# A change to a kernel

A Trainium2 kernel in raw Bass. Each change is traced through the code before it is run; then its result is given, and at the end why.

## The inputs

The reference program's inputs, by name, type and shape:

~~~text
x: float32 [1, 256, 256, 128]
L0_conv_mask: float32 [1, 256, 256]
L0_conv_ln_w: float32 [128]
L0_conv_ln_b: float32 [128]
L0_conv_w_tri: float32 [128, 4]
L0_conv_w_q: float32 [128, 128]
L0_conv_w_k: float32 [128, 128]
L0_conv_w_v: float32 [128, 128]
L0_conv_w_g: float32 [128, 128]
L0_conv_b_g: float32 [128]
L0_conv_w_o: float32 [128, 128]
L0_conv_b_o: float32 [128]
L1_conv_in_proj_w: float32 [512, 128]
L1_conv_conv_w: float32 [256, 1, 3, 3]
L1_conv_conv_b: float32 [256]
L1_conv_x_proj_w: float32 [4, 40, 256]
L1_conv_dt_projs_w: float32 [4, 256, 8]
L1_conv_dt_projs_b: float32 [4, 256]
L1_conv_A_logs: float32 [1024, 16]
L1_conv_Ds: float32 [1024]
L1_conv_ln_w: float32 [256]
L1_conv_ln_b: float32 [256]
L1_conv_out_proj_w: float32 [128, 256]
~~~

## The kernel

This version passes the check below. Parts that the changes do not touch are left out, as marked.

~~~python
from contextlib import ExitStack
import concourse.bass as bass
from concourse import mybir
P = 128
ALU = mybir.AluOpType
ACT = mybir.ActivationFunctionType
F32 = mybir.dt.float32
BF16 = mybir.dt.bfloat16
def wait(eng, sem, value):
    if not (isinstance(value, int) and value <= 0):
        eng.wait_ge(sem, value)
def turns(n, h, more=0):
    return (n - h) * 8 + 16 * more
def layer0(nc, T, N):
    HD, NH = 32, 4
    NT = N // P
# ... lines 17 to 20 left out
    with ExitStack() as ctx:
        def sb(name, shape, dt=F32):
            return ctx.enter_context(nc.sbuf_tensor(name, shape, dt))
# ... lines 24 to 34 left out
        with ExitStack() as c:
            CH, TOK = 2 * N // P, P
            xin = c.enter_context(nc.sbuf_tensor("xin", [P, 2, TOK, P], F32))
            st = c.enter_context(nc.sbuf_tensor("gst", [P, 32, CH, 6], F32))
            mvg = c.enter_context(nc.sbuf_tensor("mvg", [P, 32, 2], F32))
# ... lines 40 to 49 left out
            with nc.Block() as block:
                @block.sync
                def _(sp):
                    for k in range(CH):
                        wait(sp, s_red, k - 1)
# ... lines 55 to 61 left out
                def _(dve):
                    nc.vector.memset(mean_w[:], 1.0 / P)
                    nc.vector.memset(eps0[:], 1e-5)
                    for k in range(CH):
                        dve.wait_ge(s_x[k % 2], turns(k, k % 2, 1))
                        for gr in range(32):
                            last = nc.vector.bn_stats(st[:, gr, k], xin[:, k % 2, :, 4 * gr:4 * gr + 4])
                        last.then_inc(s_red, 1)
                    dve.wait_ge(s_red, CH)
                    for gr in range(32):
                        last = nc.vector.bn_aggr(mvg[:, gr], st[:, gr])
                    last.then_inc(s_v, 1)
# ... lines 74 to 78 left out
                    nc.vector.tensor_tensor(dev[:], dev[:], dev[:], ALU.mult).then_inc(s_v, 1)
# ... lines 80 to 95 left out
        with ExitStack() as c:
# ... lines 97 to 100 left out
            xh = c.enter_context(nc.sbuf_tensor("xh", [P, BUFS, W2, P], F32))
            bs = c.enter_context(nc.sbuf_tensor("bs", [P, BUFS, W2, 6], F32))
            mv0 = c.enter_context(nc.sbuf_tensor("mv0", [P, BUFS, W2, 2], F32))
            sd = c.enter_context(nc.sbuf_tensor("sd", [P, BUFS, W2], F32))
# ... lines 105 to 110 left out
            pt = c.enter_context(nc.psum_tensor("pt", [P, 2, 512], F32))
# ... lines 112 to 142 left out
            with nc.Block() as block:
                @block.sync
                def _(sp):
                    sp.dma_start(wtri[:], T["w_tri"], allow_slow_non_contiguous=True).then_inc(s_w, 16)
                    sp.dma_start(mk[:], T["mask"][0].rearrange("(a p) n -> p a n", p=P)).then_inc(s_w, 16)
                    def load(n, h):
                        wait(sp, s_gn, n * 2 - 7)
                        src = x_rows[bass.ds(2 * n, 2)] if not isinstance(n, int) else x_rows[2 * n:2 * n + 2]
                        sp.dma_start(xt[:, h], src.rearrange("r (a p) c -> p (r a) c", p=P)).then_inc(s_x[h], 16)
                    def store_xn(n, h):
                        sp.wait_ge(s_xo, n + 1)
                        sp.dma_start(xnT[n] if isinstance(n, int) else xnT[bass.ds(n, 1)].rearrange("o p t -> (o p) t"), xo[:, h]).then_inc(s_so[h], 16)
# ... lines 155 to 176 left out
                def _(pool):
                    def turn(n, h, stages):
# ... lines 179 to 181 left out
                        wait(pool, s_t, n - 3)
                        nc.gpsimd.tensor_tensor(xh[:, h], xt[:, h], gmx[:].unsqueeze(1).to_broadcast([P, W2, P]), ALU.subtract).then_inc(s_gn, 1)
                        pool.wait_ge(s_gn, n * 2 + 1)
                        nc.gpsimd.tensor_tensor(xh[:, h], xh[:, h], grx[:].unsqueeze(1).to_broadcast([P, W2, P]), ALU.mult).then_inc(s_gn, 1)
                    pairs(pool, turn)
                @block.vector
                def _(dve):
                    dve.wait_ge(s_w, 32)
                    nc.vector.tensor_scalar(mk[:], mk[:], 1.0, 1e9, ALU.subtract, ALU.mult).then_inc(s_m, 1)
# ... lines 191 to 200 left out
                    def turn(t, h, stages):
                        m = (h - 1) % BUFS
                        if "new" in stages:
                            dve.wait_ge(s_gn, t * 2 + 2)
                            for a in range(W2):
                                last = nc.vector.bn_stats(bs[:, h, a], xh[:, h, a])
                            last.then_inc(s_bn, 1)
# ... lines 208 to 210 left out
                        if "new" in stages:
                            dve.wait_ge(s_bn, t * 2 + 1)
                            nc.vector.memset(held0[:], 0.0)
                            for a in range(W2):
                                last = nc.vector.bn_aggr(mv0[:, h, a], bs[:, h, a])
                            last.then_inc(s_bn, 1)
                        if "mid" in stages:
                            dve.wait_ge(s_rc, t)
                            for a in range(W2):
                                last = nc.vector.tensor_scalar(xh[:, m, a], xh[:, m, a], mv0[:, m, a, 0:1], sd[:, m, a:a + 1],
                                                               ALU.subtract, ALU.mult)
                            last.then_inc(s_ln, 1)
                    pairs(dve, turn)
                @block.scalar
                def _(act):
                    def turn(t, h, stages):
# ... lines 227 to 229 left out
                        if "end" in stages:
                            n, e = t - 2, (h - 2) % BUFS
                            act.wait_ge(s_b, n + 1)
                            wait(act, s_st[e], dmas(n, e))
                            nc.scalar.copy(tr[:, e], pb[:, h % 2]).then_inc(s_tr, 1)
                        if "mid" in stages:
                            n, m = t - 1, (h - 1) % BUFS
                            act.wait_ge(s_t, n + 1)
                            wait(act, s_so[m], dmas(n, m))
# ... lines 239 to 241 left out
                def _(pe):
                    pe.wait_ge(s_w, 32)
                    def turn(t, h, stages):
                        if "end" in stages:
                            pe.wait_ge(s_xo, t - 1)
                            wait(pe, s_tr, t - 3)
                            pe.matmul(pb[:, h % 2], wtri[:], xo[:, (h - 2) % BUFS], start=True, stop=True).then_inc(s_b, 1)
                        if "mid" in stages:
                            m = (h - 1) % BUFS
                            pe.wait_ge(s_ln, t)
                            wait(pe, s_xo, t - 2)
                            for a in range(W2):
                                mm = pe.transpose(pt[:, m % 2, a * P:(a + 1) * P], xh[:, m, a], ident0[:])
                            mm.then_inc(s_t, 1)
                    pairs(pe, turn)
        with ExitStack() as c:
            def sc(name, shape, dt=F32):
                return c.enter_context(nc.sbuf_tensor(name, shape, dt))
            def sem(name):
                return c.enter_context(nc.semaphore(name))
# ... lines 262 to 287 left out
            banks = c.enter_context(nc.psum_tensor("banks", [P, 8, 512], F32))
# ... lines 289 to 321 left out
            with nc.Block() as block:
                @block.sync
                def _(sp):
# ... lines 325 to 329 left out
                    sp.dma_start(bg[:], T["b_g"].partition_broadcast(P)).then_inc(s_w, 16)
# ... lines 331 to 338 left out
                    def turn(r, h, stages):
                        if isinstance(r, int) and r == 0:
                            load_row(0, 0)
                        if "new" in stages and not (isinstance(r, int) and r == N - 1):
                            wait(sp, s_sc, r * NH)
# ... lines 344 to 353 left out
                def _(pe):
                    pe.wait_ge(s_w, 16 * 8)
                    pe.wait_ge(s_ini, 1)
                    def project(r, h):
                        pe.wait_ge(s_xn[h], turns(r, h, 1))
                        wait(pe, s_qe, r)
                        for k in range(2):
                            mm = pe.matmul(ps_qk[:, k * N:(k + 1) * N], wqk[:, k], xn[:, h], start=True, stop=True)
                        mm.then_inc(s_qk, 1)
                        wait(pe, s_ve, r * 2)
                        for a in range(NT):
                            mm = pe.matmul(ps_vg[:, a * 256:(a + 1) * 256], xn[:, h, a * P:(a + 1) * P],
                                           wvg[:].rearrange("p k c -> p (k c)"), start=True, stop=True)
                        mm.then_inc(s_vg, 1)
                    def turned(r, h):
                        for d in range(NH):
                            pe.wait_ge(s_ex, r * NH + (d + 1))
                            for k in range(NT):
                                for a in range(NT):
                                    mm = pe.transpose(banks[:, 2 + d, (k * NT + a) * P:(k * NT + a + 1) * P],
                                                      ss[:, h, d, a, k * P:(k + 1) * P], ident0[:])
                            mm.then_inc(s_tf, 1)
                    def sums(r, h, d):
                        if d == 0:
                            wait(pe, s_gs, r)
                            pe.wait_ge(s_ve, r * 2 + 1)
                        pe.wait_ge(s_ta if d % 2 else s_tv, r * 2 + (d // 2 + 1))
                        for k in range(NT):
                            mm = pe.matmul(ps_o[HD * d:HD * d + HD, 0:N], vv[:, h, k, HD * d:HD * d + HD], pT[:, d, k],
                                           start=(k == 0), stop=(k == NT - 1))
                        if d == NH - 1:
                            mm.then_inc(s_o, 1)
                    def scores(r, h, d):
# ... lines 387 to 389 left out
                        wait(pe, s_ta if d % 2 else s_tv, r * 2 + (d // 2 - 1))
                        for a in range(NT):
# ... lines 392 to 394 left out
                            mm = pe.matmul(dst, ones3[HD * d:HD * d + 3], mrow[HD * d:HD * d + 3, h], start=False, stop=True)
                        mm.then_inc(s_sc, 1)
                    def turn_factors(r):
                        pe.wait_ge(s_dn, r * 2 + 2)
                        wait(pe, s_xe, r - 1)
                        for a in range(NT):
                            mm = pe.transpose(ps_x[:, a * P:(a + 1) * P], den[:, a].rearrange("p h d -> p (h d)"), ident0[:])
                        mm.then_inc(s_gt, 1)
                    def output(r, h):
                        pe.wait_ge(s_gs, r + 1)
                        pe.wait_ge(s_xr[h], turns(r, h, 1))
                        pe.wait_ge(s_fc, min(r + 2, N) if isinstance(r, int) else r + 2)
                        wait(pe, s_xe, r)
                        for a in range(NT):
                            dst = ps_x[:, N + a * P:N + (a + 1) * P]
                            pe.matmul(dst, wo0[:], goT[:, h, a * P:(a + 1) * P], start=True, stop=False)
                            mm = pe.matmul(dst, xr[:, h, a], ident0[:], start=False, stop=True)
                        mm.then_inc(s_xf, 1)
# ... lines 413 to 432 left out
                def _(act):
                    def turn(r, h, stages):
                        if "new" in stages:
                            act.wait_ge(s_qk, r + 1)
                            wait(act, s_sc, r * NH - NH)
# ... lines 438 to 441 left out
                        if "mid" in stages:
                            for d in (1, 3):
                                act.wait_ge(s_tf, r * NH + (d + 1 - NH))
                                wait(act, s_o, r - 1)
                                nc.scalar.copy(pT[:, d].rearrange("p k n -> p (k n)"), banks[:, 2 + d]).then_inc(s_ta, 1)
                        for d in range(NH):
                            if "mid" in stages and d == 1:
                                act.wait_ge(s_gt, r)
                                wait(act, s_gs, r - 1)
                                nc.scalar.copy(fT[:], ps_x[:, 0:N]).then_inc(s_fc, 1)
                            if "new" in stages:
                                act.wait_ge(s_nm, r * NH + (d + 1))
                                for a in range(NT):
                                    last = nc.scalar.activation(ss[:, h, d, a], ss[:, h, d, a], ACT.Exp, bias=nmx[:, h, d, a:a + 1],
                                                                accum_out=se[:, h, a, d:d + 1])
                                last.then_inc(s_ex, 1)
                        if "end" in stages:
                            act.wait_ge(s_xf, r - 1)
                            wait(act, s_out[h], turns(r - 2, h))
                            wait(act, s_bn, r - 3)
# ... lines 462 to 466 left out
                def _(dve):
# ... lines 468 to 470 left out
                    def factors(r, h):
                        dve.wait_ge(s_ex, r * NH + NH)
                        dve.wait_ge(s_ge, r + 1)
                        wait(dve, s_gt, r)
                        nc.vector.scalar_tensor_tensor(out=den[:].rearrange("p a h d -> p (a h) d"),
                                                       in0=ge[:, h].rearrange("p a (h d) -> p (a h) d", h=NH), scalar=1.0,
                                                       in1=se[:, h].rearrange("p a h -> p (a h)").unsqueeze(2).to_broadcast([P, NT * NH, HD]),
                                                       op0=ALU.add, op1=ALU.mult).then_inc(s_dn, 1)
                        dve.wait_ge(s_dn, r * 2 + 1)
                        nc.vector.reciprocal(den[:], den[:]).then_inc(s_dn, 1)
                    def gated(r, h):
                        dve.wait_ge(s_o, r + 1)
                        dve.wait_ge(s_fc, r + 1)
                        wait(dve, s_xf, r - 1)
                        nc.vector.tensor_tensor(goT[:, h], ps_o[:, 0:N], fT[:], ALU.mult).then_inc(s_gs, 1)
                    def turn(r, h, stages):
                        if "new" in stages:
# ... lines 488 to 490 left out
                            nc.vector.tensor_tensor(ge[:, h], vg[:, :, 1], bg[:].unsqueeze(1).to_broadcast([P, NT, P]), ALU.add).then_inc(s_ve, 1)
                        if "mid" in stages:
                            for d in (0, 2):
                                dve.wait_ge(s_tf, r * NH + (d + 1 - NH))
                                wait(dve, s_o, r - 1)
                                nc.vector.tensor_copy(pT[:, d].rearrange("p k n -> p (k n)"), banks[:, 2 + d]).then_inc(s_tv, 1)
                            factors(r - 1, 1 - h)
                        if "new" in stages:
                            for d in range(NH):
                                dve.wait_ge(s_sc, r * NH + (d + 1))
                                nc.vector.memset(held1[:, NH * h + d:NH * h + d + 1], 0.0)
                                for a in range(NT):
                                    last = nc.vector.tensor_tensor_reduce(ss[:, h, d, a], banks[:, 2 + d, a * N:(a + 1) * N], tri[:, a, d],
                                                                          1.0, -3.0e38, ALU.add, ALU.max, mx[:, h, d, a:a + 1])
                                last.then_inc(s_sm, 1)
# ... lines 506 to 515 left out
                    def minus(r, h, d):
                        dve.wait_ge(s_sm, r * NH + (d + 1))
                        nc.vector.tensor_scalar(nmx[:, h, d], mx[:, h, d], -1.0, None, ALU.mult).then_inc(s_nm, 1)
# ... lines 519 to 526 left out
                    nc.vector.tensor_tensor(dv[:], dv[:], dv[:], ALU.mult).then_inc(s_f, 1)
# ... lines 528 to 532 left out
        with ExitStack() as c:
# ... lines 534 to 549 left out
            with nc.Block() as block:
                @block.sync
                def _(sp):
# ... lines 553 to 555 left out
                    def step(k, h):
                        wait(sp, s_n, k - 1)
# ... lines 558 to 569 left out
                def _(dve):
# ... lines 571 to 573 left out
                    def step(k, h):
                        dve.wait_ge(s_x[h], turns(k, h, 1))
                        wait(dve, s_o[h], turns(k, h))
                        nc.vector.tensor_scalar(xb[:, h, :, 1:N + 1], xa[:, h], gm[:], gs[:], ALU.subtract, ALU.mult).then_inc(s_n, 1)
                    chunks(dve, step)
def layer1(nc, T, H, W):
    NB_ROW = W // 32
    NB = (H // 16) * NB_ROW
    KS = (0, 2, 1, 3)
# ... lines 583 to 588 stand in the diff
        def sem(name):
            return ctx.enter_context(nc.semaphore(name))
        dA = ctx.enter_context(nc.psum_tensor("dA", [P, 2, 2, 512], F32))
        yps = ctx.enter_context(nc.psum_tensor("yps", [P, 4, 256], F32))
        cps = ctx.enter_context(nc.psum_tensor("cps", [P, 512], F32))
        misc = ctx.enter_context(nc.psum_tensor("misc", [P, 512], F32))
# ... lines 595 to 597 left out
        selc = sb("selc", [96, NST, P], BF16)
# ... lines 599 to 605 left out
        aneg = sb("aneg", [P, 4, 2, NST])
# ... lines 607 to 614 left out
        xc = sb("xc", [P, 2, 4, P])
        xcT = sb("xcT", [P, 4, 2 * P])
        xs = sb("xs", [P, 2, 2, 512])
        xdbl = sb("xdbl", [104, 2, 512])
        part = sb("part", [96, 2, 512], BF16)
# ... lines 620 to 634 stand in the diff
        rstd = sb("rstd", [P, 4])
        held = sb("held", [P, 1])
        g = sb("g", [P, 2, 512])
        x1 = sb("x1", [P, 2, 8, 32])
        x1w = sb("x1w", [P, 512])
        outt = sb("outt", [P, 4, P])
        bscr = nc.dram_tensor("l1_bscr", [2, NST, 512], F32, kind="Internal").ap()
        with ExitStack() as c2:
            def sb2(name, shape, dt=F32):
# ... lines 644 to 654 stand in the diff
            s_ld2 = c2.enter_context(nc.semaphore("s_ld2"))
            s_zero = c2.enter_context(nc.semaphore("s_zero1"))
            s_v = c2.enter_context(nc.semaphore("s_v1"))
            s_scaled = c2.enter_context(nc.semaphore("s_scaled"))
            s_tp = c2.enter_context(nc.semaphore("s_tp1"))
            s_cp = c2.enter_context(nc.semaphore("s_cp1"))
            s_a = c2.enter_context(nc.semaphore("s_a1"))
            with nc.Block() as block:
                @block.sync
                def _(sp):
                    loads = [
# ... lines 666 to 668 left out
                        (xpw, T["x_proj_w"].rearrange("k c d -> c k d")),
# ... lines 670 to 678 left out
                        (selF, T["selc"]),
# ... lines 680 to 687 left out
                    sp.wait_ge(s_ld2, 16 * 8)
                @block.vector
                def _(dve):
                    nc.vector.memset(dpw, 0.0).then_inc(s_zero, 1)
# ... lines 692 to 698 stand in the diff
                    for f in range(2):
                        for t in range(9):
                            last = nc.vector.tensor_scalar(tmpw[:, f * 9 + t], win[:, f], cw[:, f, t:t + 1], None, ALU.mult)
                    last.then_inc(s_scaled, 1)
                    nc.vector.tensor_copy(selc[:], selF)
# ... lines 704 to 708 left out
                    nc.vector.tensor_scalar(nident[:], ident[0:96, 0:96], -1.0, None, ALU.mult)
                    dve.wait_ge(s_v, 4)
                    for f in range(2):
                        nc.vector.tensor_scalar(dsd[:, f], ident[:], dsum[:, f:f + 1], None, ALU.mult)
                    dve.wait_ge(s_a, 1)
                    nc.vector.tensor_scalar(aneg[:], a4[:], -1.0, None, ALU.mult)
# ... lines 715 to 745 left out
                def _(pe):
# ... lines 747 to 750 left out
                    srcs = [tmpw[:, t] for t in range(18)] + [win[:, 2], win[:, 3]]
                    srcs += [xpw[:, k, f * P:(f + 1) * P] for k in range(4) for f in range(2)]
# ... lines 753 to 761 left out
        s_inp = sem("s_inp")
        s_scan = sem("s_scan")
        s_hc = sem("s_hc")
        s_cb = sem("s_cb")
        s_y = sem("s_y")
        s_yout = sem("s_yout")
        s_bst = sem("s_bst")
        s_bld = sem("s_bld")
        s_soft = sem("s_soft")
        s_dt = sem("s_dt")
        s_dtu = sem("s_dtu")
        s_mf = sem("s_mf")
        s_me = sem("s_me")
        s_xg = sem("s_xg")
        s_x1 = sem("s_x1")
# ... lines 777 to 787 left out
        JOBS = {}
        for q in range(4):
            kind = "pre" if q == 3 else "own"
            JOBS[XPROJ[q]] = (kind, "xproj", (q + 1) % 4)
            JOBS[XPROJ[q] + 1] = (kind, "split", (q + 1) % 4, 1)
            JOBS[XPROJ[q] + 2] = (kind, "split", (q + 1) % 4, 2)
            JOBS[DT0[q]] = (kind, "dt", (q + 1) % 4, 0)
            JOBS[DT1[q]] = (kind, "dt", (q + 1) % 4, 1)
        for q, u in enumerate((5, 6)):
            JOBS[u] = ("post", "unpermute", q)
        for q, u in enumerate((12, 13)):
            JOBS[u] = ("post", "turn_back", q)
        JOBS[OUT_AT] = ("post", "out", 0)
        for f, u in enumerate((21, 22)):
            JOBS[u] = ("own", "gate", f)
        TAPS = ((0, 2, 4, 6, 8, 9), (0, 1, 3, 5, 7, 8, 9))
        for f, u in enumerate((24, 29)):
            for t in range(len(TAPS[f]) - 1):
                JOBS[u + t] = ("pre", "conv", f, t)
        for q, u in enumerate((41, 42)):
# ... lines 808 to 814 stand in the diff
            return [JOBS[u] for u in sorted(JOBS) if JOBS[u][0] in kinds and fills(JOBS[u])]
        PRE = order(("pre",))
        FIRST, FULL = order(("pre", "own")), order(("pre", "own", "post"))
        LAST = order(("own", "post"))
        POST = order(("post",))
        class Phase:
            def __init__(self, kinds, jobs, b, before):
                self.kinds, self.jobs, self.b, self.before = kinds, jobs, b, before
            def misc(self, job):
                return self.before + self.jobs.index(job) + 1
            def has(self, job):
                return job is not None and job[0] in self.kinds
# ... lines 827 to 836 left out
        PRO = Phase(("pre",), PRE, -1, 0)
        pre_slots = [u for u in sorted(JOBS) if JOBS[u][0] == "pre"]
        post_slots = [u for u in sorted(JOBS) if JOBS[u][0] == "post"]
# ... lines 840 to 842 left out
        def row0(b):
            return b // NB_ROW * 8 if not isinstance(b, int) else (b // NB_ROW) * 8
        def col0(b):
            return b % NB_ROW * 32
        with nc.Block() as block:
            @block.sync
            def _(sp):
                def load_xg(b):
                    for s in range(2):
                        for q in range(2):
                            sp.dma_start(xg[:, s, 5 * q:5 * q + 5, :],
                                         xgp[:, bass.ds(row0(b) + (s * (H // 2) + 5 * q), 5), bass.ds(col0(b), 34)]).then_inc(s_xg, 16)
# ... lines 855 to 870 stand in the diff
                            dst = outd[0, bass.ds(row0(b) + s * (H // 2), 8), bass.ds(col0(b) + 8 * w, 8), :]
# ... lines 872 to 893 stand in the diff
                store(NB - 1)
                sp.wait_ge(s_ot, 16 * 8 * NB + 16)
            @block.tensor
            def _(pe):
                def job(ph, j, b):
# ... lines 899 to 901 left out
                    else:
                        n = ph.misc(j if fills(j) else ("pre", "conv", j[2], len(TAPS[j[2]]) - 2)) - 1
                        if not (isinstance(n, int) and n == 0):
                            pe.wait_ge(s_me, n)
                    if what == "conv":
# ... lines 907 to 909 left out
                        for t in range(TAPS[f][slot], TAPS[f][slot + 1]):
                            dy, dx = t // 3, t % 3
                            mm = pe.matmul(misc[:, :], wconv[:, f, t], xg[:, :, dy:dy + 8, dx:dx + 32],
                                           start=(t == 0), stop=(t == 8))
                        if t == 8:
                            mm.then_inc(s_mf, 1)
                    elif what == "to_pixels":
                        q = j[2]
                        pe.wait_ge(s_silu, b + 1)
                        for p in range(2):
                            for f in range(2):
                                mm = pe.transpose(misc[:, (2 * p + f) * P:(2 * p + f + 1) * P], xc[:, f, 2 * q + p], ident[:])
                        mm.then_inc(s_mf, 1)
                    elif what == "permute":
                        p = j[2]
                        for f in range(2):
                            mm = pe.matmul(misc[:, f * 256:f * 256 + 256], xcT[:, p, f * P:(f + 1) * P], pfwd[:], start=True, stop=True)
                        mm.then_inc(s_mf, 1)
                    elif what == "xproj":
                        step = j[2]
                        for f in range(2):
                            mm = pe.matmul(misc[0:104, :], wx[:, KS[step], f], xs[:, KS[step] % 2, f],
                                           start=(f == 0), stop=(f == 1))
                        mm.then_inc(s_mf, 1)
# ... lines 934 to 941 left out
                    elif what == "unpermute":
                        q = j[2]
                        pe.wait_ge(s_yout, b * 4 + 4)
                        for p in range(2):
                            for o in range(2):
                                mm = pe.matmul(misc[:, p * 256:p * 256 + 256], pbwd[:, o], yT[:, 2 * q + p, o * 256:o * 256 + 256],
                                               start=(o == 0), stop=(o == 1))
                        mm.then_inc(s_mf, 1)
                    elif what == "turn_back":
# ... lines 951 to 953 left out
                        for f in range(2):
                            for p in range(2):
                                mm = pe.transpose(misc[:, (2 * f + p) * P:(2 * f + p + 1) * P], yp[:, 2 * q + p, f * P:(f + 1) * P], ident[:])
                        mm.then_inc(s_mf, 1)
                    elif what == "out":
                        pe.wait_ge(s_g, b + 1)
                        pe.wait_ge(s_x1w, b + 1)
                        for p in range(4):
# ... lines 962 to 964 left out
                            mm = pe.matmul(dst, x1w[:, p * P:(p + 1) * P], ident[:], start=False, stop=True)
                        mm.then_inc(s_mf, 1)
                def spread_c(ph, u):
                    step = u // NST
                    if u % NST == 0:
                        pe.wait_ge(s_me, ph.misc(("own" if step else "pre", "split", step, 2)))
                    pe.matmul(cps[:, :], selc[:, u % NST], part[:, u // NST % 2], start=True, stop=True).then_inc(s_cb, 1)
                for u in pre_slots:
                    job(PRO, JOBS[u], 0)
                spread_c(PRO, 0)
                def body(ph):
                    b = ph.b
                    last = "pre" not in ph.kinds
                    for u in range(UN):
                        pe.wait_ge(s_hc, b * UN + (u + 1))
                        if u + 1 < UN:
                            spread_c(ph, u + 1)
                        elif not last:
                            spread_c(ph, 0)
                        first = u % 32 == 0
                        for p in range(4):
# ... lines 986 to 992 stand in the diff
                        if u in DS_AT:
                            p = DS_AT.index(u)
                            for f in range(2):
                                pe.matmul(yps[:, p, f * P:(f + 1) * P], xs[:, 0, f, p * P:(p + 1) * P], dsd[:, f],
                                          start=False, stop=False, skip_group_check=True)
                        j = JOBS.get(u)
                        if ph.has(j):
                            job(ph, j, {"pre": b + 1, "own": b, "post": b - 1}[j[0]])
                n = phases(pe, body)
                for u in post_slots:
                    job(Phase(("post",), POST, NB, n), JOBS[u], NB - 1)
            @block.scalar
            def _(act):
                def take(ph, j, b):
# ... lines 1007 to 1014 left out
                    elif what == "gate":
                        wait(act, s_g, b)
                        nc.scalar.copy(sz[:, j[2]].rearrange("p w (r x) -> p r w x", x=8),
                                       misc[:].rearrange("p (r w x) -> p r w x", w=4, x=8)).then_inc(s_me, 1)
                    elif what == "permute":
                        p = j[2]
                        wait(act, s_dtu, b * 4)
                        nc.scalar.copy(xs[:, :, :, p * P:(p + 1) * P].rearrange("p o f l -> p f o l"),
                                       misc[:].rearrange("p (f o l) -> p f o l", f=2, o=2)).then_inc(s_me, 1)
                    elif what == "xproj":
                        n = b * 4 + j[2]
                        wait(act, s_bst, n * 16 - 16)
                        nc.scalar.copy(xdbl[:, j[2] % 2], misc[0:104, :])
                        wait(act, s_cb, n * NST - NST)
                        nc.scalar.copy(part[:, j[2] % 2], misc[0:96, :]).then_inc(s_me, 1)
                    elif what == "split":
                        for r in range(32 * j[3], 96, 32):
                            last = nc.scalar.copy(part[r:r + 32, j[2] % 2], misc[r:r + 32, :])
                        last.then_inc(s_me, 1)
                    elif what == "dt":
# ... lines 1035 to 1037 left out
                        wait(act, s_dt, n)
                        if f == 0:
                            wait(act, s_dtu, n - 1)
# ... lines 1041 to 1052 left out
                def silus(ph, conv, gate):
                    nc.scalar.preload_act_table(ACT.Silu)
                    act.wait_ge(s_me, ph.misc(("pre", "conv", 1, len(TAPS[1]) - 2) if conv else ("own", "gate", 1)))
                    if gate:
                        last = nc.scalar.activation(sz[:], sz[:], ACT.Silu)
                    if conv:
                        last = nc.scalar.activation(xc[:], xc[:], ACT.Silu)
                    last.then_inc(s_silu, 1)
# ... lines 1061 to 1068 left out
                    nc.scalar.activation(rstd[:], mv[:, :, 1], ACT.Ln, bias=epsc[:]).then_inc(s_rs, 1)
                    act.wait_ge(s_rs, b * 2 + 1)
                    nc.scalar.activation(rstd[:], rstd[:], ACT.Exp, scale=-0.5).then_inc(s_rs, 1)
                def decay(v, b):
                    step, st = v // NST, v % NST
# ... lines 1074 to 1083 stand in the diff
                        last = nc.scalar.activation(out[:, f, :, lo:hi],
                                                    dtv[:, step % 2, f].rearrange("p (s l) -> p s l", l=P)[:, :, lo:hi],
                                                    ACT.Exp, scale=aneg[:, KS[step], f, st:st + 1])
                    last.then_inc(s_dec, 1)
                def residual(b):
# ... lines 1089 to 1091 left out
                def order_out(o, b):
                    act.wait_ge(s_y, b * UN + 32 * (o + 1))
                    for h in range(2):
                        nc.scalar.copy(yT[:, 2 * h:2 * h + 2, 256 * o:256 * o + 256],
                                       yps[:, 2 * h:2 * h + 2]).then_inc(s_yout, 1)
                nc.scalar.preload_act_table_set(TABLES)
                for u in pre_slots:
# ... lines 1099 to 1124 stand in the diff
                end = Phase(("post",), POST, NB, n)
                order_out(1, NB - 1)
                for u in post_slots:
                    take(end, JOBS[u], NB - 1)
                    if JOBS[u] == ("post", "unpermute", 1):
# ... lines 1130 to 1132 left out
            def _(dve):
# ... lines 1134 to 1139 left out
                        dve.wait_ge(s_ot, b * 128 + 16)
                        nc.vector.tensor_copy(outt[:], misc[:].rearrange("p (w c) -> p w c", w=4)).then_inc(s_me, 1)
                def scan(v, b):
                    step = v // NST
                    dve.wait_ge(s_dec, b * UN + (v + 1))
# ... lines 1145 to 1158 stand in the diff
                    n = b * 4 + step
                    dve.wait_ge(s_soft, n * 2 + 2)
                    nc.vector.tensor_tensor(dtv[:, step % 2], vab[:], dtv[:, step % 2], ALU.add).then_inc(s_dt, 1)
                def ln_stats(ph, b):
                    dve.wait_ge(s_me, ph.misc(("post", "unpermute", 1)))
                    for p in range(4):
                        last = nc.vector.bn_stats(bst[:, p], yp[:, p])
                    last.then_inc(s_stat, 1)
                    dve.wait_ge(s_stat, b * 2 + 1)
                    nc.vector.memset(held[:], 0.0)
                    for p in range(4):
                        last = nc.vector.bn_aggr(mv[:, p], bst[:, p])
                    last.then_inc(s_stat, 1)
                def ln_apply(b):
                    dve.wait_ge(s_rs, b * 2 + 2)
                    for p in range(4):
                        last = nc.vector.tensor_scalar(yp[:, p], yp[:, p], mv[:, p, 0:1], rstd[:, p:p + 1],
                                                       ALU.subtract, ALU.mult)
                    last.then_inc(s_ln, 1)
# ... lines 1178 to 1181 left out
                def body(ph):
                    b = ph.b
                    last = "pre" not in ph.kinds
                    for u in range(UN):
                        if u + 1 < UN:
                            scan(u + 1, b)
                        elif not last:
                            scan(0, b + 1)
                        times_c(u, b)
                        j = JOBS.get(u - 2 if u == OUT_AT + 2 else u - 1)
                        if ph.has(j) and u != OUT_AT + 1:
                            take(ph, j, {"pre": b + 1, "own": b, "post": b - 1}[j[0]])
                        for q in range(4):
                            if u == DT_AT[q] and not (q == 3 and last):
                                dt_of((q + 1) % 4, b + 1 if q == 3 else b)
                        if "post" in ph.kinds and u == LN_AT:
                            ln_stats(ph, b - 1)
                        if "post" in ph.kinds and u == LN_AT + 2:
                            ln_apply(b - 1)
                n = phases(dve, body)
                end = Phase(("post",), POST, NB, n)
                ln_stats(end, NB - 1)
                ln_apply(NB - 1)
# ... lines 1205 to 1220 stand in the diff
                def gated(ph, b):
                    pool.wait_ge(s_me, ph.misc(("post", "turn_back", 1)))
                    nc.gpsimd.tensor_tensor(g[:], g[:], sz[:].rearrange("p f w c -> p f (w c)"), ALU.mult).then_inc(s_g, 1)
                dtu_of(0, 0)
                for v in range(3):
                    inputs(v, 0)
                def body(ph):
                    b = ph.b
                    last = "pre" not in ph.kinds
                    for u in range(UN):
                        if u + 3 < UN:
                            inputs(u + 3, b)
                        elif not last:
                            inputs(u + 3 - UN, b + 1)
                        for q in range(4):
                            at = ((q + 1) % 4, b + 1 if q == 3 else b)
                            if q == 3 and last:
# ... lines 1238 to 1280 left out
def kernel(**inputs):
# ... lines 1282 to 1291 left out
    N = inputs["x"].shape[1]
# ... lines 1293 to 1295 left out
~~~

## The check

Each version is built for the chip and then run in the instruction-level simulator with its race detector on. The run must end, and the outputs must be finite and agree with the reference within bounds. A version can fail by a data race, a semaphore race, a deadlock, NaN or inf, wrong values, a read of memory that it has not written, or a refusal by the build. The simulator fills memory that was never written with NaN and refuses most reads of bytes that still belong to an earlier tile.

## Change 1, to the kernel above

~~~diff
--- before.py
+++ after.py
@@ -583,6 +583,7 @@
     TABLES = "natural_log_exp_and_others"
     NST = 16
     UN = 4 * NST
+    HB = 2
     with ExitStack() as ctx:
         def sb(name, shape, dt=F32):
             return ctx.enter_context(nc.sbuf_tensor(name, shape, dt))
@@ -620,15 +621,12 @@
         vab = sb("vab", [P, 2, 512])
         dtv = sb("dtv", [P, 2, 2, 512])
         dtu = sb("dtu", [P, 2, 2, 512])
-        bb = sb("bb", [P, 2, NST, 512])
+        bb = sb("bb", [P, 4, 4, 512])
         dbu = sb("dbu", [P, 4, 2, 512])
-        dA2 = sb("dA2", [P, 2, 2, 512])
         hst = sb("hst", [P, 4, 1024])
-        hc = sb("hc", [P, 2, 1024])
+        hc = sb("hc", [P, HB, 1024])
         sz = sb("sz", [P, 2, 4, P])
         yT = sb("yT", [P, 4, 512])
-        def dec(v):
-            return dA[:, v % 4] if v % 4 < 2 else dA2[:, v % 4 - 2]
         yp = xcT
         bst = sb("bst", [P, 4, 6])
         mv = sb("mv", [P, 4, 2])
@@ -644,11 +642,12 @@
                 return c2.enter_context(nc.sbuf_tensor(name, shape, dt))
             win = xs.rearrange("p a b c -> p (a b c)")[:, 0:512].rearrange("p (t c) -> p t c", t=4)
             cw = sb2("cw", [P, 2, 9])
-            tmpw = bb[:, 0].rearrange("p a b -> p (a b)")[:, 0:18 * P].rearrange("p (t c) -> p t c", c=P)
-            xpw = bb[0:40, 1].rearrange("p a b -> p (a b)")[:, 0:1024].rearrange("p (k d) -> p k d", k=4)
+            bbf = bb.rearrange("p q a b -> p (q a b)")
+            tmpw = bbf[:, 0:18 * P].rearrange("p (t c) -> p t c", c=P)
+            xpw = bbf[0:40, 18 * P:18 * P + 1024].rearrange("p (k d) -> p k d", k=4)
             dpw = dbu.rearrange("p a b c -> p (a b c)")[:, 0:8 * 104].rearrange("p (k f r) -> p k f r", k=4, f=2)
             opw = hst.rearrange("p a b -> p (a b)")[:, 0:256]
-            selF = bb[0:96, 1].rearrange("p a b -> p (a b)")[:, 1024:1024 + NST * P].rearrange("p (k d) -> p k d", k=NST)
+            selF = bbf[0:96, 18 * P + 1024:18 * P + 1024 + NST * P].rearrange("p (k d) -> p k d", k=NST)
             dsr = sb2("dsr", [P, 4, 2])
             a4 = sb2("a4", [P, 4, 2, NST])
             s_ld = c2.enter_context(nc.semaphore("s_ld1"))
@@ -692,7 +691,6 @@
                     nc.vector.memset(wx[:], 0.0).then_inc(s_v, 1)
                     nc.vector.memset(zeros[:], 0.0)
                     nc.vector.memset(dA[:], 0.0)
-                    nc.vector.memset(dA2[:], 0.0)
                     nc.vector.memset(epsc[:], 1e-5)
                     dve.wait_ge(s_ld, 16 * 14)
                     dve.wait_ge(s_v, 1)
@@ -808,7 +806,7 @@
             JOBS[u] = ("pre", "to_pixels", q)
         for p, u in enumerate((43, 44, 45, 46)):
             JOBS[u] = ("pre", "permute", p)
-        DS_AT, LN_AT, GATED_AT, SILU_AT = (7, 8, 9, 10), 8, 15, 35
+        DS_AT, LN_AT, GATED_AT, SILU_AT = (7, 8, 9, 10), 8, 15, 37
         def fills(job):
             return not (job[1] == "conv" and job[3] < len(TAPS[job[2]]) - 2)
         def order(kinds):
@@ -855,16 +853,18 @@
                 def load_x1(b):
                     for s in range(2):
                         sp.dma_start(x1[:, s], x1d[:, bass.ds(row0(b) + s * (H // 2), 8), bass.ds(col0(b), 32)]).then_inc(s_x1, 16)
-                def send_b(ph, step, b):
+                def write_b(ph, step, b):
                     n = b * 4 + step
                     sp.wait_ge(s_me, ph.misc(("own" if step else "pre", "xproj", step)))
                     if not (isinstance(n, int) and n < 2):
-                        sp.wait_ge(s_bld, 16 * n - 16)
+                        sp.wait_ge(s_bld, 64 * n - 64)
                     sp.dma_start(bscr[step % 2], xdbl[16:32, step % 2, :]).then_inc(s_bst, 16)
                     sp.wait_ge(s_bst, n * 16 + 16)
-                    if not (isinstance(n, int) and n < 2):
-                        sp.wait_ge(s_inp, n * 16 - 16)
-                    sp.dma_start(bb[:, step % 2], bscr[step % 2].partition_broadcast(P)).then_inc(s_bld, 16)
+                def load_b(q, b):
+                    step = q // 4
+                    if not (isinstance(b, int) and b * UN + 4 * q < 16):
+                        sp.wait_ge(s_inp, b * UN + (4 * q - 12))
+                    sp.dma_start(bb[:, q % 4], bscr[step % 2, 4 * (q % 4):4 * (q % 4) + 4].partition_broadcast(P)).then_inc(s_bld, 16)
                 def store(b):
                     for s in range(2):
                         for w in range(4):
@@ -872,22 +872,33 @@
                             sp.dma_start(dst, outt[64 * s:64 * s + 64, w, :]).then_inc(s_ot, 16)
                 sp.sem_inc(s_ot, 16)
                 load_xg(0)
-                send_b(PRO, 0, 0)
+                write_b(PRO, 0, 0)
+                for q in range(4):
+                    load_b(q, 0)
                 def body(ph):
                     b = ph.b
                     if "post" in ph.kinds:
                         load_x1(b - 1)
-                    send_b(ph, 1, b)
-                    send_b(ph, 2, b)
+                    write_b(ph, 1, b)
+                    for q in range(4, 8):
+                        load_b(q, b)
+                    write_b(ph, 2, b)
+                    load_b(8, b)
                     if "pre" in ph.kinds:
                         sp.wait_ge(s_mf, ph.misc(("own", "gate", 1)))
                         load_xg(b + 1)
                     if "post" in ph.kinds:
                         sp.wait_ge(s_me, ph.misc(("post", "out", 0)))
                         store(b - 1)
-                    send_b(ph, 3, b)
+                    for q in range(9, 12):
+                        load_b(q, b)
+                    write_b(ph, 3, b)
+                    for q in range(12, 16):
+                        load_b(q, b)
                     if "pre" in ph.kinds:
-                        send_b(ph, 0, b + 1)
+                        write_b(ph, 0, b + 1)
+                        for q in range(4):
+                            load_b(q, b + 1)
                 phases(sp, body)
                 load_x1(NB - 1)
                 sp.wait_ge(s_me, len(PRE) + len(FIRST) + (NB - 2) * len(FULL) + len(LAST) + len(POST))
@@ -986,7 +997,7 @@
                             if first and p % 2 == 0 and (u or not (isinstance(b, int) and b == 0)):
                                 pe.wait_ge(s_yout, b * 4 + (2 if u else 0) - 1 + p // 2)
                             for f in range(2):
-                                mm = pe.matmul(yps[:, p, f * P:(f + 1) * P], hc[:, u % 2, f * 512 + p * P:f * 512 + (p + 1) * P],
+                                mm = pe.matmul(yps[:, p, f * P:(f + 1) * P], hc[:, u % HB, f * 512 + p * P:f * 512 + (p + 1) * P],
                                                ident[:], is_transpose=True, start=first and p % 2 == 0 and f == 0,
                                                stop=(u % 32 == 31), skip_group_check=True)
                         mm.then_inc(s_y, 1)
@@ -1074,10 +1085,10 @@
                     back = KS[step] >= 2
                     if st == 0:
                         act.wait_ge(s_dt, b * 4 + step + 1)
-                    wait(act, s_scan, b * UN + (v - 3))
-                    out = dec(v).rearrange("p f (s l) -> p f s l", l=P)
+                    wait(act, s_scan, b * UN + (v - 1))
+                    out = dA[:, v % 2].rearrange("p f (s l) -> p f s l", l=P)
                     lo, hi = (0, P - 1) if back else (1, P)
-                    if st < 4:
+                    if st < 2:
                         at = P - 1 if back else 0
                         nc.scalar.copy(out[:, :, :, at], zeros[:].rearrange("p (f s) -> p f s", f=2))
                     for f in range(2):
@@ -1099,26 +1110,26 @@
                     take(PRO, JOBS[u], 0)
                     if JOBS[u] == ("pre", "conv", 1, len(TAPS[1]) - 2):
                         silus(PRO, True, False)
-                for v in range(4):
+                for v in range(2):
                     decay(v, 0)
                 def body(ph):
                     b = ph.b
                     last = "pre" not in ph.kinds
                     for u in range(UN):
+                        if u + 2 < UN:
+                            decay(u + 2, b)
+                        elif not last:
+                            decay(u + 2 - UN, b + 1)
                         if u == 0 and "post" in ph.kinds:
                             order_out(1, b - 1)
                         if u == 32:
                             order_out(0, b)
-                        if u + 4 < UN:
-                            decay(u + 4, b)
-                        elif not last:
-                            decay(u + 4 - UN, b + 1)
-                        j = JOBS.get(u)
+                        j = JOBS.get(u - 2)
                         if ph.has(j):
                             take(ph, j, {"pre": b + 1, "own": b, "post": b - 1}[j[0]])
                         if u == SILU_AT:
                             silus(ph, not last, True)
-                        if u == LN_AT + 1 and "post" in ph.kinds:
+                        if u == LN_AT + 2 and "post" in ph.kinds:
                             rstd_of(b - 1)
                             residual(b - 1)
                 n = phases(act, body)
@@ -1145,14 +1156,14 @@
                     dve.wait_ge(s_inp, b * UN + (v + 1))
                     wait(dve, s_hc, b * UN + (v - 3))
                     way = slice(None, None, -1) if KS[step] >= 2 else slice(None)
-                    nc.vector.tensor_tensor_scan(hst[:, v % 4, way], dec(v).rearrange("p f c -> p (f c)")[:, way],
+                    nc.vector.tensor_tensor_scan(hst[:, v % 4, way], dA[:, v % 2].rearrange("p f c -> p (f c)")[:, way],
                                                  dbu[:, v % 4].rearrange("p f c -> p (f c)")[:, way],
                                                  0.0, ALU.mult, ALU.add).then_inc(s_scan, 1)
                 def times_c(v, b):
                     dve.wait_ge(s_scan, b * UN + (v + 1))
                     dve.wait_ge(s_cb, b * UN + (v + 1))
                     wait(dve, s_y, b * UN + (v - 1))
-                    nc.vector.tensor_tensor(hc[:, v % 2].rearrange("p (f c) -> p f c", f=2),
+                    nc.vector.tensor_tensor(hc[:, v % HB].rearrange("p (f c) -> p f c", f=2),
                                             hst[:, v % 4].rearrange("p (f c) -> p f c", f=2),
                                             cps[:].unsqueeze(1).to_broadcast([P, 2, 512]), ALU.mult).then_inc(s_hc, 1)
                 def dt_of(step, b):
@@ -1205,16 +1216,15 @@
                 take(end, ("post", "out", 0), NB - 1)
             @block.gpsimd
             def _(pool):
-                def pool_wait(sem, value):
-                    pool.wait_ge(sem, value)
                 def inputs(v, b):
                     step, st = v // NST, v % NST
                     if st == 0:
                         pool.wait_ge(s_dtu, b * 4 + step + 1)
-                        pool.wait_ge(s_bld, b * 64 + (16 * step + 16))
+                    if v % 4 == 0:
+                        pool.wait_ge(s_bld, b * 256 + (4 * v + 16))
                     wait(pool, s_scan, b * UN + (v - 3))
                     nc.gpsimd.tensor_tensor(dbu[:, v % 4], dtu[:, step % 2],
-                                            bb[:, step % 2, st].unsqueeze(1).to_broadcast([P, 2, 512]), ALU.mult).then_inc(s_inp, 1)
+                                            bb[:, v // 4 % 4, v % 4].unsqueeze(1).to_broadcast([P, 2, 512]), ALU.mult).then_inc(s_inp, 1)
                 def dtu_of(step, b):
                     pool.wait_ge(s_dt, b * 4 + (step + 1))
                     nc.gpsimd.tensor_tensor(dtu[:, step % 2], dtv[:, step % 2], xs[:, KS[step] % 2], ALU.mult).then_inc(s_dtu, 1)
~~~

### Trace

1. Hunks in order.
 - `HB = 2` is new.
 - `bb` goes from `[P, 2, NST, 512]` to `[P, 4, 4, 512]`. `dA2` and `dec` go, and `hc` is sized by `HB`.
 - `bbf` re-bases `tmpw`, `xpw` and `selF`.
 - The memset of `dA2` goes.
 - `SILU_AT` moves from 35 to 37.
 - `send_b` splits into `write_b` (`bscr`, `s_bst`) and `load_b` (`bb`, `s_bld`, `s_inp`). The sync body is reordered.
 - The transposes read `hc[:, u % HB]`.
 - `decay` uses two PSUM slots, waits `v - 1`, and zeroes columns for `st < 2`.
 - The scalar body runs `decay(u + 2)` first, takes `JOBS.get(u - 2)`, and runs `rstd_of` at `LN_AT + 2`.
 - The vector scan reads `dA[:, v % 2]`.
 - gpsimd waits `s_bld` every fourth `v` and reads `bb[:, v // 4 % 4, v % 4]`.

2. Space and aliases. `bb` shrinks from 2·16·512 to 4·4·512 elements per partition, and `dA2` leaves, so SBUF falls. `bbf` has 8192 columns. `tmpw` takes 0..2303, `xpw` 2304..3327 and `selF` 3328..5375: disjoint and inside. These are setup scratch in an earlier block, and every use goes through the re-based names.

3. `HB`. Writer `hc[:, v % HB]` and reader `hc[:, u % HB]` both use modulus 2. `wait(dve, s_y, b * UN + (v - 1))` means transposes through v-2 have finished before the slot is rewritten. This is unchanged in substance.

4. Two `dA` slots: can the activation overwrite a slot still being scanned? `decay(2)` waits `s_scan` >= 1, so scan 0, the last reader of slot 0, is complete. `decay(35)` waits 34, so scan 33 is complete. Each slot is 2·512 fp32, two whole banks. ScalarE on slot 1 and VectorE on slot 0 are therefore in different banks, as the Trainium skill's PSUM page demands. The wait closes it.

5. The zero column. The boundary column changes with direction at a step change. `st` 0 and 1 land on slots 0 and 1, so both are refreshed at each step. Later decays write only `lo:hi`, leaving that column zero. The scan has one PSUM tensor input and one SBUF input, which is legal.

6. Does the scalar order hang? At u=32 it runs `decay(34)`, needing scan 32. The vector engine issues scan 32 at u=31, whose decay was issued at u=30. Then `order_out(0)` needs `s_y` 32, from transposes of u=31, which depend on `times_c(31)` and not on `order_out(0)`. At u=10 `rstd_of` follows `decay(12)`, which needs scan 11's predecessor, index 10, issued at vector u=9. `ln_apply` at vector u=10 then waits for `s_rs`. No cycle appears.

7. `SILU_AT`. `TAPS[1]` has seven entries, so conv f=1 occupies u = 29..34, the filling one at 34. Taking u-2 puts that evacuation at scalar u=36, before `silus` at 37. At 35 the wait would have stood ahead of its own producer if that job is the scalar engine's. The first `to_pixels` job is at 41. `XPROJ`, `DT0`, `DT1` and `OUT_AT` are left out, so late jobs beyond u=61 cannot be checked.

8. `bb` reuse. `load_b(4, 0)` rewrites slot 0 and waits `s_inp` >= 4·4-12 = 4: inputs 0..3, the readers of chunk 0, are done. `load_b(8, 0)` waits 20, so inputs 16..19, readers of chunk 4, are done. `load_b(15, 0)` waits 48, covering chunk 11's inputs 44..47. For b=1, `load_b(0, 1)` waits 64-12 = 52, covering 48..51, chunk 12's. Overwrite protection holds by count.

9. `bscr` shapes: `bscr[step % 2, 4*(q%4):...+4].partition_broadcast(P)` is [P, 4, 512], matching `bb[:, q % 4]`. `load_b` follows `sp.wait_ge(s_bst, n * 16 + 16)`, so its source row has landed.

10. Does the reader of `bb` know its own chunk has landed? Prologue: `for q in range(4): load_b(q, 0)`. For b=0 and q=0..3, `b * UN + 4 * q` is 0, 4, 8, 12, all under 16, so no wait stands between them. Four DMAs issue back to back on the sync queue, each `.then_inc(s_bld, 16)` on the one semaphore.
 gpsimd at v=0 does `pool.wait_ge(s_bld, b * 256 + (4 * v + 16))`, that is 16, and reads `bb[:, 0, 0]`. At v=4 it waits 32, at v=8 48, at v=12 64.
 The total in flight is 64, so 16 can be made of increments of loads 0, 1, 2 and 3 mixed.

11. Does queue order rescue it? The Trainium skill's DMA page says completion is not FIFO per issuing engine. The +1s come from up to 16 SDMA engines finishing independently. It describes this very case: two DMAs in flight sharing a semaphore let a wait pass before the earlier one has landed, since the later one's early completions fill the count. With load 0 at 15 and load 1 at 1, the count is 16 while one engine's partitions of chunk 0 are still unwritten. Same queue and same engine is therefore no ordering between the increments of loads 0 and 1.

12. Did the former code have the same overlap? It issued one load per step, 16 per step. `send_b(ph, 1, b)` first waited `s_me` for xproj of step 1, taken by the scalar engine inside the body. At slot u that follows `decay(u + 4)`, which waits `s_scan` u+1. A scan waits `s_inp`, and that input had waited `s_bld` 16. So the earlier load was finished before the next was issued. The new prologue has no such chain between loads 0 and 1.

13. Steady state repeats it. `load_b(4..7)` wait only `s_inp` 4, 8, 12, 16. When load 4 issues at `s_inp` 4, gpsimd has passed only the wait of 16. `write_b` with n=2 waits `s_bld` >= 64·2-64 = 64 before rewriting `bscr[0]`. By then loads 4..7 also increment. At v=16 the wait for 80 can include increments of loads 5..7.

14. Remaining sync ordering. `load_b(8)` needs `s_inp` 20, then the gate's `s_mf` at u=22, then the out job's `s_me`. Chunk 9 is first needed by inputs v=36, issued at gpsimd u=33. The gate comes earlier; `OUT_AT` is unseen. No hang shows.

15. Weighing. Slot reuse, PSUM banks, zero columns and aliases hold. The fault met first is step 10: the wait for 16 on `s_bld` at v=0, with four unordered loads counting into it. It exists on every schedule as a wait that different increments can satisfy. The stale read of `bb` is its consequence. The forecast is that the race detector reports a semaphore race on `s_bld`. The remaining doubt is whether it treats one queue's DMAs as ordered, which the Trainium skill denies.

Verdict before the run: it fails with a semaphore race (chance of passing: 12 in 100).

### Result

The version failed with a semaphore race.

~~~text
SemaphoreRace: Pool (I-9361) waits for semaphore $188 s_bld >= 16, which can be met by SP (I-3258) (incremented it to 16) and also by SP (I-3261) (incremented it to 64): on hardware the wait may pass after either.
~~~

## Trying a fix

Step 10 of the trace found it. Pool (I-9361) is the wait for 16 on `s_bld` at v=0; SP (I-3258), reaching 16, and SP (I-3261), reaching 64, fit the first and fourth prologue `load_b`. The wait for 80 at v=16 in step 13 shares the fault, so each of the four `bb` slots gets its own count.

~~~diff
--- before.py
+++ after.py
@@ -765,5 +765,5 @@
         s_yout = sem("s_yout")
         s_bst = sem("s_bst")
-        s_bld = sem("s_bld")
+        s_bld = [sem(f"s_bld{k}") for k in range(4)]
         s_soft = sem("s_soft")
         s_dt = sem("s_dt")
@@ -858,5 +858,6 @@
                     sp.wait_ge(s_me, ph.misc(("own" if step else "pre", "xproj", step)))
                     if not (isinstance(n, int) and n < 2):
-                        sp.wait_ge(s_bld, 64 * n - 64)
+                        for k in range(4):
+                            sp.wait_ge(s_bld[k], 16 * n - 16)
                     sp.dma_start(bscr[step % 2], xdbl[16:32, step % 2, :]).then_inc(s_bst, 16)
                     sp.wait_ge(s_bst, n * 16 + 16)
@@ -865,5 +866,5 @@
                     if not (isinstance(b, int) and b * UN + 4 * q < 16):
                         sp.wait_ge(s_inp, b * UN + (4 * q - 12))
-                    sp.dma_start(bb[:, q % 4], bscr[step % 2, 4 * (q % 4):4 * (q % 4) + 4].partition_broadcast(P)).then_inc(s_bld, 16)
+                    sp.dma_start(bb[:, q % 4], bscr[step % 2, 4 * (q % 4):4 * (q % 4) + 4].partition_broadcast(P)).then_inc(s_bld[q % 4], 16)
                 def store(b):
                     for s in range(2):
@@ -1222,5 +1223,5 @@
                         pool.wait_ge(s_dtu, b * 4 + step + 1)
                     if v % 4 == 0:
-                        pool.wait_ge(s_bld, b * 256 + (4 * v + 16))
+                        pool.wait_ge(s_bld[v // 4 % 4], b * 64 + (16 * step + 16))
                     wait(pool, s_scan, b * UN + (v - 3))
                     nc.gpsimd.tensor_tensor(dbu[:, v % 4], dtu[:, step % 2],
~~~

Each slot is loaded once per step, hence 16 per step and 64 per block. Its next load waits on `s_inp` for inputs that followed the wait on its previous load, so no two loads of one slot are in flight together. `write_b` then needs 16 * n - 16 on all four. Three more semaphores are taken. The remaining doubt is a left-out use of `s_bld`, or a deadlock from the shifted scalar jobs whose slots are not printed. Chance of passing: 84 in 100.

The patched version passed the check.

The pass confirms that the per-slot counts close the race and that neither doubt in the forecast, a left-out use of `s_bld` or a deadlock, came true; the patched version was not run on a chip. It cures the fault and keeps the split loads. The four waits in `write_b` add no order: by then the previous step's last `load_b` has waited `s_inp` 16 * n - 16.

## Why change 1 failed

The rule comes from the Trainium skill's DMA page: completion is not FIFO per issuing engine, and two DMAs in flight on one semaphore can fill each other's count.

In the kernel before the change, likely this wait's load stood alone. The next `send_b` waited for step 1's xproj evacuation, which followed a scan that needed `s_bld` 16.

A chip would be harmed: the wait can pass with part of `bb[:, 0]` unwritten, and `dbu` takes stale bytes (not run).

The trace in hindsight. The forecast was right. Steps 10 and 11 decided it, and they hold. Recounted: `s_inp` waits 4, 20, 48 and 52, conv slots 29 to 34, `selF` ending at column 5375. Step 13's wait, `s_bld` 64 before rewriting `bscr`, becomes in the patched version a wait on each slot's semaphore; once Pool's waits are sound, `s_inp` already orders that rewrite. Step 13 left out a wait: `load_b(4, 0)` also follows the wait on `s_me` in `write_b(ph, 1, b)`, behind a `decay` that waited on `s_scan`. So Pool may have passed more than the wait of 16 by then; how far depends on the left-out `XPROJ`. The result settles step 15's doubt: the detector does not take the increments of these loads on one queue as ordered for this wait. Steps 7 and 14 rested partly on the left-out `XPROJ` and `OUT_AT`; the patched version's pass shows no hang or slot fault there.

To carry over. When several DMAs can be in flight on one semaphore, as here where one load is split, check every wait that counts only some of them. Each increment that it does not count must be ordered after the wait, or after the increments that it counts. A semaphore for each load in flight removes the question, and a wait for the earlier load between issues gives the order.
